# A change to a kernel

A Trainium2 kernel in raw Bass. Each change is traced through the code before it is run; then its result is given, and at the end why.

## The inputs

From the reference program:

~~~python
kernel_name = 'mk_adaln_d2_jaxref_r4_4881b5'
~~~

The reference program's inputs, by name, type and shape:

~~~text
L0_attn_query: float32 [4, 1024, 256]
L0_attn_Wq: float32 [256, 256]
L0_attn_bq: float32 [256]
L0_attn_Wk: float32 [256, 256]
L0_attn_bk: float32 [256]
L0_attn_Wv: float32 [256, 256]
L0_attn_bv: float32 [256]
L0_attn_Wo: float32 [256, 256]
L0_attn_bo: float32 [256]
L0_attn_conv_w: float32 [16, 16, 3]
L0_attn_conv_b: float32 [16]
L0_ffn_W_fc: float32 [1024, 256]
L0_ffn_W_proj: float32 [256, 1024]
L0_c: float32 [4, 256]
L0_wmod: float32 [256, 1536]
L1_attn_Wq: float32 [256, 256]
L1_attn_bq: float32 [256]
L1_attn_Wk: float32 [256, 256]
L1_attn_bk: float32 [256]
L1_attn_Wv: float32 [256, 256]
L1_attn_bv: float32 [256]
L1_attn_Wu: float32 [256, 256]
L1_attn_bu: float32 [256]
L1_attn_Wo: float32 [256, 256]
L1_attn_bo: float32 [256]
L1_attn_scale: float32 [256]
L1_ffn_Wg: float32 [256, 8]
L1_ffn_W1: float32 [8, 256, 512]
L1_ffn_W2: float32 [8, 256, 512]
L1_ffn_W3: float32 [8, 512, 256]
L1_c: float32 [4, 256]
L1_wmod: float32 [256, 1536]
~~~

## The kernel

This version passes the check below. Parts that the changes do not touch are left out, as marked.

~~~python
from contextlib import ExitStack
import numpy as np
import concourse.bass as bass
from concourse import mybir
ALU = mybir.AluOpType
ACT = mybir.ActivationFunctionType
AX = mybir.AxisListType.X
F32 = mybir.dt.float32
F32R = mybir.dt.float32r
F16 = mybir.dt.float16
BF16 = mybir.dt.bfloat16
# ... lines 12 to 17 stand in the diff
    H0, _, KS = conv_w.shape
    D0 = E // H0
    H1, D1 = 8, E // 8
    F = W_fc.shape[0]
    NX, _, HID = W1.shape
    T = S // P
    C = E // P
    FC = F // P
    HC = HID // P
    G = 2
    TG = T // G
    N = S // G
    TILES = H0 * T
    NK = H0 - 1
    NMOD = 6 * E
# ... lines 33 to 39 stand in the diff
    NBK = (TOP * B * S + NX * (BLK - 1)) // BLK
    TRASH = NX * REGION
    ROWS = TRASH + (NBK - TOP * B * S // BLK + 1) * BLK
# ... lines 43 to 48 stand in the diff
            return ctx.enter_context(nc.sbuf_tensor(name, shape, dt))
        def sem(name):
            return ctx.enter_context(nc.semaphore(name))
        ident = sb("ident", [P, P])
# ... lines 53 to 55 left out
        eps_ln = sb("eps_ln", [P, 1])
        WqT0 = sb("WqT0", [P, C, E])
        WkT0 = sb("WkT0", [P, C, E])
        WvT0 = sb("WvT0", [P, C, E])
        WoT0 = sb("WoT0", [P, C, E])
# ... lines 61 to 76 left out
        X = sb("X", [P, T, E])
        MOD = sb("MOD", [P, 2, 6, E])
        Hn = sb("Hn", [P, T, E])
        hT = sb("hT", [P, C, S])
# ... lines 81 to 85 left out
        stats = sb("stats", [P, T, 6])
        mv = sb("mv", [P, T, 2])
        std = sb("std", [P, T])
        rstd = sb("rstd", [P, T])
# ... lines 90 to 96 stand in the diff
        pool_tick = sb("pool_tick", [P, T])
# ... lines 98 to 101 left out
        before = sb("before", [P, P], BF16)
        every = sb("every", [P, P], BF16)
        chosen = sb("chosen", [P, T, NX], BF16)
        place = sb("place", [P, TOP * T], U32)
        place_all = sb("place_all", [P, B, TOP * T])
        weight_all = sb("weight_all", [P, B, TOP * T])
        region = sb("region", [P, NX])
        free_row = sb("free_row", [P, NX])
# ... lines 110 to 116 stand in the diff
            if len(shape) == 1:
                return flat
            if len(shape) == 2:
                return flat.rearrange("p (a b) -> p a b", b=shape[1])
# ... lines 121 to 127 stand in the diff
        stage_mod = [at(26 + 12 * l, C, NMOD) for l in range(2)]
        QT = at(0, C, S)
# ... lines 130 to 134 left out
        A = at(32, T, E)
# ... lines 136 to 138 left out
        Kt_hi = [at(16 + 8 * i, C, S, space=split) for i in range(2)]
        Kt_lo = [at(32 + 8 * i, C, S, space=split) for i in range(2)]
        Kt = [Hn[:, :, :].rearrange("p (c a) e -> p c (a e)", c=C), hT[:, :, :]]
# ... lines 142 to 153 stand in the diff
        kT = [hT[:, 1, i * E:(i + 1) * E].rearrange("p (c n) -> p c n", c=C) for i in range(3)]
        qexps = [at(40 + 4 * i, C, 4, P) for i in range(2)]
# ... lines 156 to 159 left out
        H3 = at(16, T, E)
# ... lines 161 to 192 left out
        bank = [ctx.enter_context(nc.psum_tensor(f"bank{i}", [P, 512], F32)) for i in range(4)]
        score_a = ctx.enter_context(nc.psum_tensor("score_a", [P, 1024], F32))
        score_b = ctx.enter_context(nc.psum_tensor("score_b", [P, 1024], F32))
        scores = [score_a, score_b]
        wide = [score_a[:, 0:512], score_a[:, 512:1024], score_b[:, 0:512], score_b[:, 512:1024]]
# ... lines 198 to 207 left out
        s_modcp = sem("s_modcp")
# ... lines 209 to 215 stand in the diff
        s_std = sem("s_std")
        s_h = sem("s_h")
        s_hT_ps = sem("s_hT_ps")
        s_hT = sem("s_hT")
# ... lines 220 to 224 left out
        s_k0 = sem("s_k0")
# ... lines 226 to 237 left out
        s_att = sem("s_att")
        s_at_ps = sem("s_at_ps")
        s_at = sem("s_at")
# ... lines 241 to 243 left out
        s_fc = sem("s_fc")
# ... lines 245 to 251 stand in the diff
        s_neg = sem("s_neg")
# ... lines 253 to 258 left out
        s_zero = sem("s_zero")
# ... lines 260 to 305 left out
        for i, (_, dst, slot) in enumerate(square_weights):
            blocks = [stage_sq[i][:, oc, ic * P:(ic + 1) * P] for ic in range(C) for oc in range(C)]
            wt_banks.append((blocks, dst[:, :, :] if slot is None else dst[:, :, slot * E:(slot + 1) * E]))
        for ic in range(C):
            for half in range(2):
                blocks = [stage_fc[:, 4 * half + k, ic * P:(ic + 1) * P] for k in range(4)]
                wt_banks.append((blocks, WfcT[:, ic:ic + 1, half * 512:(half + 1) * 512]))
        for pair in range(FC // 2):
            blocks = [stage_proj[:, oc, f * P:(f + 1) * P] for f in (2 * pair, 2 * pair + 1) for oc in range(C)]
# ... lines 315 to 320 stand in the diff
        def _(sp):
            for i, (w, _, _) in enumerate(square_weights):
                sp.dma_start(stage_sq[i], w.rearrange("(o p) i -> p o i", p=P)).then_inc(s_load, 16)
            sp.dma_start(stage_fc, W_fc.rearrange("(o p) i -> p o i", p=P)).then_inc(s_load, 16)
            sp.dma_start(stage_proj, W_proj.rearrange("(o p) i -> p o i", p=P)).then_inc(s_load, 16)
            sp.dma_start(Wg_sb[:, :, :], Wg.rearrange("(c p) x -> p c x", p=P)).then_inc(s_load, 16)
# ... lines 327 to 356 stand in the diff
                    sp.wait_ge(s_w12_lo, 2 * k - 2)
                for i, w in enumerate((W1, W2)):
                    sp.dma_start(W12s[s][:, C * i:C * i + C, :],
                                 w[e].rearrange("(c p) h -> p c h", p=P)).then_inc(s_w12[s], 16)
                return e
            def block_rows(k, s, wait):
                row = sp.value_load(table[0:1, 1, bass.ds(k, 1)], min_val=0, max_val=ROWS - BLK)
# ... lines 364 to 381 left out
            sp.wait_ge(s_modrow, 1)
            for l in range(2):
# ... lines 384 to 402 stand in the diff
            fetch_block(1, 1, False, False)
            for b in range(B - 1):
                sp.dma_start(XF[b], res_dram[b]).then_inc(s_fin_in, 16)
            for b in range(B):
                sp.dma_start(gb_rows[:, b, :],
                             mod_rows_dram[1, b, 5 * E:6 * E].partition_broadcast(P)).then_inc(s_fin_in, 16)
# ... lines 409 to 423 left out
        def _(pool):
# ... lines 425 to 445 left out
            def tick(m):
                return nc.gpsimd.tensor_tensor(pool_tick[:, m:m + 1], ident[:, 0:1], ident[:, 0:1], ALU.mult)
            def convolve_keys(b, h, i):
                for c in range(C):
                    pool.wait_ge(s_ktap, b * (NK * C) + (h - 1) * C + c + 1)
                    tick(0)
                    for t in (1, 2):
                        nc.gpsimd.tensor_scalar(tap, K_raw[:, c, t:t + S], filt_h[i][:, c, t:t + 1], None, ALU.mult)
                        nc.gpsimd.drain()
                        last = nc.gpsimd.tensor_tensor(Kt[i][:, c, :], Kt[i][:, c, :], tap, ALU.add)
                        if t == 2:
                            last.then_inc(s_kt, 1)
                        nc.gpsimd.drain()
# ... lines 459 to 463 left out
            def split_v(b, h, i):
# ... lines 465 to 471 left out
                nc.gpsimd.tensor_tensor(part[2], V_rest, part[1], ALU.subtract).then_inc(s_vhead, 1)
            def prepare_head(b, h, i, ahead):
                split_keys(b, h + 1, 1 - i)
                pool.wait_ge(s_pv, b * TILES + h * T + 1)
                tick(1)
                split_v(b, h + 1, 1 - i)
# ... lines 478 to 497 stand in the diff
                nc.gpsimd.drain()
# ... lines 499 to 541 left out
        def _(pe):
            mm = nc.tensor.matmul
# ... lines 544 to 562 left out
            for i, (blocks, _) in enumerate(wt_banks):
                if i >= 4:
                    pe.wait_ge(s_wt_sb, i - 3)
                for k, blk in enumerate(blocks):
# ... lines 567 to 589 stand in the diff
                    else:
# ... lines 591 to 625 left out
            def attention_head(b, h, i, last_head):
                for qt in range(T):
                    transpose_probs(b, h, qt)
                    if qt + 2 < T:
# ... lines 630 to 635 stand in the diff
                if j < T:
                    if ready is not None:
                        pe.wait_ge(ready, need)
                    if j >= 2:
                        pe.wait_ge(s_at, n + j - 1)
                    for c in range(C):
                        last = nc.tensor.transpose(bank[j % 2][:, c * P:(c + 1) * P], src[:, c * P:(c + 1) * P],
                                                   ident[:, :])
                    last.then_inc(s_at_ps, 1)
            def project_out_mm(b, layer, j, srcT, WoT):
# ... lines 646 to 652 left out
                    last.then_inc(s_op, 1)
# ... lines 654 to 660 stand in the diff
                        pe.wait_ge(s_relu, b * (G * FC) + n - 3)
# ... lines 662 to 664 left out
                    last.then_inc(s_fc, 1)
# ... lines 666 to 672 stand in the diff
                            last = mm(bank[2 + i][:, k * E:(k + 1) * E], hid[:, f, j * P:(j + 1) * P],
# ... lines 674 to 680 stand in the diff
                        pe.wait_ge(s_p1sb, b * T + j - 1)
# ... lines 682 to 726 left out
            def three(dst, w_hi, w_lo, x_hi, x_lo, start, stop):
                mm(dst, w_hi, x_hi, start=start, stop=False)
# ... lines 729 to 748 stand in the diff
                pe.wait_ge(s_xr[s], seen)
# ... lines 750 to 792 left out
            def experts():
# ... lines 794 to 798 left out
                with pe.Fori(1, (NBK - 3) // 2) as pair:
                    for s in range(2):
# ... lines 801 to 809 stand in the diff
                score_tile(b, 0, 0, 0)
                score_tile(b, 0, 0, 1)
                with pe.Fori(0, H0 // 2 - 1) as pair:
                    for i in range(2):
# ... lines 814 to 822 stand in the diff
                    transpose_norm(b, 1, g)
# ... lines 824 to 850 left out
        def _(act):
            def copy(dst, src):
                return nc.scalar.activation(dst, src, ACT.Copy)
# ... lines 854 to 868 left out
            for l in range(2):
                for n in range(3):
                    act.wait_ge(s_modps, 3 * l + n + 1)
                    copy(mod_rows[:, l, n * 512:(n + 1) * 512], wide[n + 1][0:B, :]).then_inc(s_modcp, 1)
            for i, (_, dst) in enumerate(wt_banks):
                act.wait_ge(s_wt_ps, i + 1)
# ... lines 875 to 881 stand in the diff
                roots(b, k, g)
# ... lines 883 to 890 stand in the diff
                copy(filt_h[i][:, :, :], filt[:, :, bass.ds(h, 1), :].rearrange("p c h t -> p c (h t)"))
            def first_tap(h, i, c):
                nc.scalar.activation(Kt[i][:, c, :], K_raw[:, c, 0:S], ACT.Copy,
                                     scale=filt[:, c, bass.ds(h, 1), 0]).then_inc(s_ktap, 1)
            def exponentials(b, h, qt):
                act.wait_ge(s_max, b * TILES + h * T + qt + 1)
                nc.scalar.activation(SC[qt % 2], scores[qt % 2][:, :], ACT.Exp,
                                     bias=exp_bias[:, qt % 2:qt % 2 + 1]).then_inc(s_exp, 1)
# ... lines 899 to 904 stand in the diff
                                             bank[half][:, :], ACT.Copy, scale=PSCALE).then_inc(s_pt_hi, 1)
                    if qt + 1 < T:
# ... lines 907 to 912 stand in the diff
                        if qt < C:
                            first_tap(h + 2, i, qt)
                    if not last_head and 3 <= qt < 3 + C:
                        act.wait_ge(s_kt, b * (NK * C) + h * C + (qt - 3) + 1)
                        keys_hi(b, h + 1, 1 - i, qt - 3)
            def project_out(b, layer, j, srcT):
                n = b * 2 * T + layer * T
                act.wait_ge(s_at_ps, n + j + 1)
                if j >= 2:
                    act.wait_ge((s_op_even, s_op)[j % 2], b * T + layer * (T // 2) + j // 2)
                copy(srcT[j % 2].rearrange("p a b -> p (a b)"), bank[j % 2][:, 0:E]).then_inc(s_at, 1)
            def ffn(b, g):
                for f in range(FC + 1):
                    n = g * FC + f
                    if f < FC:
                        act.wait_ge(s_fc, b * (G * FC) + n + 1)
                        if n >= 2:
                            act.wait_ge(s_hid, b * (G * FC) + n - 1)
                        nc.scalar.activation(relu[n % 2], wide[n % 4], ACT.Relu).then_inc(s_relu, 1)
                    if f > 0:
                        act.wait_ge(s_relu, b * (G * FC) + n)
                        if g == 1 and f == 1:
                            act.wait_ge(s_y, b * 4 + 2)
# ... lines 936 to 944 stand in the diff
                    if k < TG:
                        act.wait_ge(s_p1, b * T + j + 1)
                        copy(T1[:, j, :], scores[j % 2][:, :]).then_inc(s_p1sb, 1)
# ... lines 948 to 1015 left out
            def weigh_first(n):
                act.wait_ge(s_yg[n % RING], 16 * TOP * (n // RING + 1))
                if n >= 2:
# ... lines 1019 to 1029 stand in the diff
                    else:
                        dst, bias = QT[:, oc, g * N:(g + 1) * N], bq_col
                    nc.scalar.activation(dst, wide[u % 4], ACT.Identity, bias=bias[:, oc:oc + 1]).then_inc(s_qk_act, 1)
                nc.scalar.drain()
                for c in range(C):
                    copy(Q_hi[:, c, :], QT[:, c, :]).then_inc(s_q_hi, 1)
                for c in range(C):
                    act.wait_ge(s_k0, b * C + c + 1)
                    keys_hi(b, 0, 0, c)
                filter_head(1, 1)
                nc.scalar.drain()
# ... lines 1041 to 1053 stand in the diff
                    roots(b, 1, g)
# ... lines 1055 to 1082 left out
        def _(dve):
# ... lines 1084 to 1117 left out
            def row(l, m, n):
# ... lines 1119 to 1131 stand in the diff
                V_.drain()
                for j in range(g * TG, (g + 1) * TG):
                    last = V_.bn_aggr(mv[:, j, :], stats[:, j, :])
                last.then_inc(s_var, 1)
                V_.drain()
# ... lines 1137 to 1149 stand in the diff
                    V_.tensor_scalar(Kt[0][:, c, :], K_raw[:, c, 0:S], filt[:, c, 0, 0:1], None, ALU.mult)
# ... lines 1151 to 1158 left out
            def largest(b, h, qt, after=None):
# ... lines 1160 to 1165 left out
                    dve.wait_ge(s_pv, after)
# ... lines 1167 to 1175 stand in the diff
                        last = V_.scalar_tensor_tensor(out=PT_lo[:, ks, :].rearrange("p a b -> p (a b)"),
                                                       in0=bank[half][:, :], scalar=PSCALE,
                                                       in1=PT_hi[:, ks, :].rearrange("p a b -> p (a b)"),
                                                       op0=ALU.mult, op1=ALU.subtract)
                    last.then_inc(s_pt_lo, 1)
                    if qt + 2 < T:
                        largest(b, h, qt + 2, after=t + 1)
                    elif not last_head:
# ... lines 1184 to 1190 stand in the diff
                    V_.reciprocal(row_inv[:, qt, bass.ds(h, 1)], pv[:, 0:1])
                    if last_head:
                        V_.drain()
# ... lines 1194 to 1199 stand in the diff
                    dve.wait_ge(s_op, b * T + layer * (T // 2) + i + 1)
                    V_.tensor_tensor(buf, bank[2 + i % 2][:, :].rearrange("p (k e) -> p k e", k=2),
                                     bias[:, :].unsqueeze(1).to_broadcast([P, 2, E]), ALU.add).then_inc(s_op_used, 1)
                    V_.drain()
                    V_.tensor_tensor(buf, buf, row(layer, 2, 2), ALU.mult)
                    V_.drain()
                    V_.tensor_tensor(X[:, js, :], X[:, js, :], buf, ALU.add)
                    V_.drain()
                    if i % 2 == 1:
# ... lines 1209 to 1225 stand in the diff
            def activate1(b, g):
# ... lines 1227 to 1233 left out
                for k in range(TG):
                    j = g * TG + k
                    V_.scalar_tensor_tensor(out=T1[:, j, 0:2 * E], in0=T1[:, j, 0:2 * E], scalar=0.0, in1=EX[:, k, :],
                                            op0=ALU.max, op1=ALU.add).then_inc(s_elu, 1)
                V_.drain()
# ... lines 1239 to 1245 stand in the diff
                    r = slice(32 * h, 32 * h + 32)
                    last = V_.tensor_copy(qexps[j % 2][r, :, h, :], wide[j % 2][r, 0:E].rearrange("p (c n) -> p c n", c=C))
# ... lines 1248 to 1282 left out
            def router(b):
                L, eq, one1, L2, one2, cmb = gate
# ... lines 1285 to 1317 left out
                V_.tensor_tensor(weight_all[:, bass.ds(b, 1), T:2 * T].rearrange("p a t -> p (a t)"), top[:, 3, :],
# ... lines 1319 to 1328 stand in the diff
                for k, rows in enumerate((eq, cmb)):
# ... lines 1330 to 1421 left out
            def combine(n):
# ... lines 1423 to 1425 left out
                V_.scalar_tensor_tensor(out=y, in0=y, scalar=weight_all[:, b, T + j:T + j + 1], in1=weighed[n % 2],
                                        op0=ALU.mult, op1=ALU.add)
                V_.drain()
# ... lines 1429 to 1437 stand in the diff
                V_.drain()
# ... lines 1439 to 1443 left out
                for c in range(C):
                    dve.wait_ge(s_kt_hi, b * (H0 * C) + c + 1)
                    V_.tensor_tensor(Kt_lo[0][:, c, :], Kt[0][:, c, :], Kt_hi[0][:, c, :].bitcast(F32),
                                     ALU.subtract).then_inc(s_kt_lo, 1)
                for u in range(8, 12):
                    j = 2 * (u - 8)
# ... lines 1450 to 1461 stand in the diff
                    norm(b, 2, g)
                for g in range(G):
# ... lines 1464 to 1485 left out
def kernel(**inputs):
# ... lines 1487 to 1492 left out
    for name in _INS:
        a = _np.ascontiguousarray(inputs[name])
        arrays[f"in_{name}_dram"] = a
        args.append(nc.dram_tensor(f"in_{name}_dram", a.shape, _mybir.dt.from_np(a.dtype), kind="ExternalInput").ap())
    for i, (shape, dtype) in enumerate(_OUTS):
        dt = _mybir.dt.from_np(_np.dtype(dtype))
        args.append(nc.dram_tensor(f"out_{i}_dram", shape, dt, kind="ExternalOutput").ap())
# ... lines 1500 to 1503 left out
~~~

## The check

Each version is built for the chip and then run in the instruction-level simulator with its race detector on. The run must end, and the outputs must be finite and agree with the reference within bounds. A version can fail by a data race, a semaphore race, a deadlock, NaN or inf, wrong values, a read of memory that it has not written, or a refusal by the build. The simulator fills memory that was never written with NaN and refuses most reads of bytes that still belong to an earlier tile.

## Change 1, to the kernel above

~~~diff
--- before.py
+++ after.py
@@ -12,6 +12,25 @@
 U32 = mybir.dt.uint32
 I32 = mybir.dt.int32
 P = 128
+def spike_levels(steps, beta, threshold):
+    def spikes(y):
+        mem, n = np.float32(0), 0
+        for _ in range(steps):
+            reset = np.float32(mem - threshold > 0)
+            mem = np.float32(np.float32(np.float32(beta * mem) + y) - np.float32(reset * threshold))
+            n += int(mem - threshold > 0)
+        return n
+    levels = []
+    for k in range(1, steps + 1):
+        lo, hi = (int(np.array([v], np.float32).view(np.int32)[0]) for v in (0.0, 2.0 * float(threshold)))
+        while hi - lo > 1:
+            mid = (lo + hi) // 2
+            if spikes(np.array([mid], np.int32).view(np.float32)[0]) < k:
+                lo = mid
+            else:
+                hi = mid
+        levels.append(float(np.array([lo], np.int32).view(np.float32)[0]))
+    return levels
 def adaln_two_layer_kernel(nc, query, Wq0, bq0, Wk0, bk0, Wv0, bv0, Wo0, bo0, conv_w, conv_b, W_fc, W_proj, c0, wmod0,
                            Wq1, bq1, Wk1, bk1, Wv1, bv1, Wu1, bu1, Wo1, bo1, scale1, Wg, W1, W2, W3, c1, wmod1, out):
     B, S, E = query.shape
@@ -33,7 +52,8 @@
     VP = 3
     VW = 1 + VP * D0
     PSCALE = float(2 ** 15)
-    NLN = 4
+    NLN = 3
+    STEPS, BETA, THRESHOLD = 5, np.float32(0.9), np.float32(1.0)
     TOP = 2
     BLK = 2 * P
     REGION = B * S + BLK
@@ -43,6 +63,7 @@
     mod_rows_dram = nc.dram_tensor("mod_rows_scratch", (2, B, NMOD), F32, kind="Internal").ap()
     routed_dram = nc.dram_tensor("routed_rows_scratch", (ROWS, E), F32, kind="Internal").ap()
     expert_dram = nc.dram_tensor("expert_rows_scratch", (NBK * BLK, E), F32, kind="Internal").ap()
+    heads_dram = nc.dram_tensor("heads_scratch", (B, S, E), F32, kind="Internal").ap()
     resid_dram = nc.dram_tensor("residual_scratch", (B, S, E), F32, kind="Internal").ap()
     with ExitStack() as ctx:
         def sb(name, shape, dt=F32):
@@ -90,7 +111,6 @@
         V_head = [sb(f"V_head{i}", [P, T, VW], BF16) for i in range(2)]
         exp_bias = sb("exp_bias", [P, 2])
         row_inv = sb("row_inv", [P, T, H0])
-        x_next1 = sb("x_next1", [P, 2, 2 * E])
         KV = [sb(f"KV{i}", [P, C, P]) for i in range(2)]
         kv_new = sb("kv_new", [P, C, P])
         V_rest = kv_new[:, 0, :].rearrange("p (t d) -> p t d", d=D0)
@@ -110,7 +130,9 @@
         count = sb("count", [P, NBK])
         KB = 256
         work = sb("work", [P, 52 * KB + 16])
-        split = sb("split", [P, 64 * KB], F32R)
+        with nc.sbuf_tensor("split", [P, 64 * KB], F32R) as split:
+            pass
+        arena = sb("arena", [P, 64 * KB])
         def at(kib, *shape, space=work):
             n = int(np.prod(shape))
             flat = space[:, int(kib * KB):int(kib * KB) + n]
@@ -121,7 +143,10 @@
             if len(shape) == 3:
                 return flat.rearrange("p (a b c) -> p a b c", b=shape[1], c=shape[2])
             raise ValueError(shape)
-        X_next = [at(48 + 1 / 16, 2, 2 * E), x_next1[:, :, :]]
+        MODA = MOD[:, :, :, :].rearrange("p l m e -> p (l m) e")[:, 0:2 * (B + 1), :].rearrange(
+            "p (b m) e -> p b m e", m=2)
+        h0 = at(0, T, E)
+        levels = spike_levels(STEPS, BETA, THRESHOLD)
         stage_sq = [at(2 * i, C, E) for i in range(9)]
         stage_fc = at(18, FC, E)
         stage_proj = hT[:, :, :]
@@ -142,12 +167,10 @@
         AT = [at(28 + i, C, P) for i in range(2)]
         prod = at(30, 2, E)
         hid = at(0, FC, N)
-        neg = at(16, TG, E)
-        Y = at(20, TG, E)
-        leak = at(24, TG, E)
         cnt = at(28, TG * E // 2).bitcast(BF16).rearrange("p (t e) -> p t e", e=E)
         relu = [at(32 + 2 * i, N) for i in range(2)]
         gained = at(36, TG, E)
+        AL = at(0, T, E, space=arena)
         T1 = at(0, T, 4 * E)
         EX = at(32, TG, 2 * E)
         qT = [hT[:, 0, i * E:(i + 1) * E].rearrange("p (c n) -> p c n", c=C) for i in range(3)]
@@ -209,7 +232,15 @@
         s_modrow = sem("s_modrow")
         s_modst = sem("s_modst")
         s_const = sem("s_const")
-        s_next = sem("s_next")
+        s_moda = sem("s_moda")
+        s_md = sem("s_md")
+        s_al = sem("s_al")
+        s_afree = sem("s_afree")
+        s_var0 = sem("s_var0")
+        s_std0 = sem("s_std0")
+        s_h0 = sem("s_h0")
+        s_hT0_ps = sem("s_hT0_ps")
+        s_hT0 = sem("s_hT0")
         s_x = sem("s_x")
         s_out = sem("s_out")
         s_var = sem("s_var")
@@ -245,7 +276,7 @@
         s_relu = sem("s_relu")
         s_hid = sem("s_hid")
         s_y = sem("s_y")
-        s_ysb = sem("s_ysb")
+        s_spk = sem("s_spk")
         s_p1 = sem("s_p1")
         s_p1sb = sem("s_p1sb")
         s_t1 = sem("s_t1")
@@ -315,6 +346,7 @@
             wt_banks.append((blocks, WprojT[:, 2 * pair:2 * pair + 2, :]))
         x_dram = query.rearrange("b (t p) e -> b p t e", p=P)
         out_dram = out.rearrange("b (t p) e -> b p t e", p=P)
+        a_dram = heads_dram.rearrange("b (t p) e -> b p t e", p=P)
         res_dram = resid_dram.rearrange("b (t p) e -> b p t e", p=P)
         block = ctx.enter_context(nc.Block())
         @block.sync
@@ -327,30 +359,32 @@
             def load_batch(b, g):
                 tiles = slice(g * TG, (g + 1) * TG)
                 sp.dma_start(X[:, tiles, :], x_dram[b, :, tiles, :]).then_inc(s_x, 16)
-            def load_mod(b, l, landed):
+            def load_mod(b, l):
                 sp.dma_start(MOD[:, l, :, :].rearrange("p m e -> p (m e)"),
-                             mod_rows_dram[l, b, :].partition_broadcast(P)).then_inc(landed, 16)
-            def load_next(b):
+                             mod_rows_dram[l, b, :].partition_broadcast(P)).then_inc(s_md, 16)
+            def attention_batch(b):
+                sp.wait_ge(s_h0, 2 * (b + 1))
                 for g in range(G):
-                    for a in range(2):
-                        first = g * TG + 2 * a
-                        sp.dma_start(X_next[g][:, a, :].rearrange("p (k e) -> p k e", k=2),
-                                     x_dram[b, :, first:first + 2, :]).then_inc(s_next, 16)
-            def batch(b, last_batch):
-                if not last_batch:
-                    sp.wait_ge(s_h, b * (NLN * G) + 2)
-                    load_next(b + 1)
-                    sp.wait_ge(s_h, b * (NLN * G) + 6)
-                    load_mod(b + 1, 0, s_next)
+                    load_batch((b + 1) % B, g)
+                sp.wait_ge(s_att, (b + 1) * T)
+                sp.dma_start(a_dram[b], A[:, :, :]).then_inc(s_afree, 16)
+            def load_heads(b):
+                sp.dma_start(AL, a_dram[b]).then_inc(s_al, 16)
+            def batch(b):
+                if b < B - 1:
+                    sp.wait_ge(s_at, b * 2 * T + T)
+                    load_heads(b + 1)
+                    sp.wait_ge(s_h, b * (NLN * G) + 4)
+                    load_mod(b + 1, 0)
                     for g in range(G):
                         tiles = slice(g * TG, (g + 1) * TG)
-                        sp.wait_ge(s_h, b * (NLN * G) + 7 + g)
+                        sp.wait_ge(s_h, b * (NLN * G) + 5 + g)
                         sp.dma_start(res_dram[b, :, tiles, :], X[:, tiles, :]).then_inc(s_xres, 16)
+                    load_mod(b + 1, 1)
                     sp.wait_ge(s_xres, (b + 1) * G * 16)
                     sp.wait_ge(s_scat, (b + 1) * TOP * T * 16)
                     for g in range(G):
                         load_batch(b + 1, g)
-                    load_mod(b + 1, 1, s_x)
             def block_weights(k, s, wait):
                 e = sp.value_load(table[0:1, 0, bass.ds(k, 1)], min_val=0, max_val=NX - 1)
                 if wait:
@@ -384,19 +418,25 @@
                 sp.dma_start(mod_rows_dram[l], mod_rows[:, l, :]).then_inc(s_modst, 16)
             sp.wait_ge(s_modst, 32)
             sp.wait_ge(s_wt_sb, len(wt_banks))
-            load_next(0)
-            load_mod(0, 0, s_next)
             for g in range(G):
                 load_batch(0, g)
-            load_mod(0, 1, s_x)
+            for b in range(B + 1):
+                sp.dma_start(MODA[:, b, :, :].rearrange("p m e -> p (m e)"),
+                             mod_rows_dram[0, b % B, 0:2 * E].partition_broadcast(P)).then_inc(s_moda, 16)
             sp.wait_ge(s_ident, 1)
             for x in range(NX + 1):
                 first, rows = x * REGION, REGION if x < NX else ROWS - TRASH
                 sp.dma_start(routed_dram[first:first + rows, :].rearrange("(p k) e -> p k e", p=P),
                              blank.unsqueeze(1).to_broadcast([P, rows // P, E])).then_inc(s_blank, 16)
-            with sp.Fori(0, B - 1) as b:
-                batch(b, False)
-            batch(B - 1, True)
+            for b in range(B):
+                attention_batch(b)
+            sp.wait_ge(s_h0, 2 * (B + 1))
+            for l in range(2):
+                load_mod(0, l)
+            sp.wait_ge(s_afree, 16 * (B + 1))
+            load_heads(0)
+            for b in range(B):
+                batch(b)
             sp.wait_ge(s_scat, B * TOP * T * 16)
             sp.wait_ge(s_table1, 1)
             fetch_block(0, 0, False, False)
@@ -478,20 +518,20 @@
                 if ahead:
                     convolve_keys(b, h + 2, i)
             with pool.Fori(0, B) as b:
-                pool.wait_ge(s_k0, (b + 1) * C)
-                convolve_keys(b, 1, 1)
                 pool.wait_ge(s_v, b * 4 + 4)
                 tick(1)
                 split_v(b, 0, 0)
+                convolve_keys(b, 1, 1)
                 with pool.Fori(0, H0 // 2 - 1) as pair:
                     for i in range(2):
                         prepare_head(b, pair * 2 + i, i, True)
                 prepare_head(b, H0 - 2, 0, False)
-                nc.gpsimd.drain()
-                for i in range(2):
-                    last = nc.gpsimd.memset(qexps[i], 0.0)
-                nc.gpsimd.drain()
-                tick(3).then_inc(s_zero, 1)
+            nc.gpsimd.drain()
+            for i in range(2):
+                nc.gpsimd.memset(qexps[i], 0.0)
+            nc.gpsimd.drain()
+            tick(3).then_inc(s_zero, 1)
+            with pool.Fori(0, B) as b:
                 for j in range(T):
                     pool.wait_ge(s_p1sb, b * T + j + 1)
                     nc.gpsimd.tensor_tensor(T1[:, j, :], T1[:, j, :], bqkvu_row[:, :], ALU.add).then_inc(s_t1, 1)
@@ -567,23 +607,32 @@
                     last = nc.tensor.transpose(bank[i % 4][:, k * P:(k + 1) * P], blk, ident[:, :])
                 last.then_inc(s_wt_ps, 1)
             def transpose_norm(b, k, g):
+                n = b * (NLN * G) + (k - 1) * G
                 for c in range(C):
-                    pe.wait_ge(s_h, b * (NLN * G) + k * G + g + 1)
+                    pe.wait_ge(s_h, n + g + 1)
                     if g == 1:
-                        pe.wait_ge(s_hT, b * (NLN * G * C) + (k * G) * C + c + 1)
+                        pe.wait_ge(s_hT, n * C + c + 1)
                     for j in range(TG):
-                        src = (Hn, Hn, Hn, H3)[k]
+                        src = (Hn, Hn, H3)[k - 1]
                         last = nc.tensor.transpose(bank[c][:, j * P:(j + 1) * P],
                                                    src[:, g * TG + j, c * P:(c + 1) * P], ident[:, :])
                     last.then_inc(s_hT_ps, 1)
+            def transpose_first(seen, g):
+                pe.wait_ge(s_h0, seen + g + 1)
+                for c in range(C):
+                    for j in range(TG):
+                        last = nc.tensor.transpose(wide[2 * g + c][:, j * P:(j + 1) * P],
+                                                   h0[:, g * TG + j, c * P:(c + 1) * P], ident[:, :])
+                    last.then_inc(s_hT0_ps, 1)
             def project_qkv(b):
-                pe.wait_ge(s_hT, b * 16 + 4)
                 for u in range(12):
-                    if u >= 4:
+                    if u < 4:
+                        pe.wait_ge(s_hT0, b * 4 + 2 + 2 * (u // 2))
+                    else:
                         pe.wait_ge(s_qk_act, b * 8 + u - 3)
                     dst = wide[u % 4]
                     if u < 8:
-                        w, oc, g = (WkT0, WqT0)[u // 4], (u % 4) // 2, u % 2
+                        w, oc, g = (WkT0, WqT0)[u // 4], u % 2, (u % 4) // 2
                         for c in range(C):
                             last = mm(dst, w[:, c, oc * P:(oc + 1) * P], hT[:, c, g * N:(g + 1) * N],
                                       start=(c == 0), stop=(c == C - 1))
@@ -630,6 +679,8 @@
                         score_tile(b, h, i, qt + 2)
                     elif not last_head:
                         score_tile(b, h + 1, 1 - i, qt + 2 - T)
+                    else:
+                        transpose_first(b * G + G, qt + 2 - T)
                     times_v(b, h, i, qt)
             def project_out(b, layer, j, src, srcT, WoT, ready, need):
                 n = b * 2 * T + layer * T
@@ -654,7 +705,7 @@
                 else:
                     last.then_inc(s_op_even, 1)
             def ffn(b, g):
-                pe.wait_ge(s_hT, b * 16 + 4 + 2 * g + 2)
+                pe.wait_ge(s_hT, b * 12 + 2 * g + 2)
                 for f in range(FC):
                     n = g * FC + f
                     if n >= 4:
@@ -666,7 +717,7 @@
                 pe.wait_ge(s_hid, b * (G * FC) + (g + 1) * FC)
                 for i in range(2):
                     if g == 1:
-                        pe.wait_ge(s_ysb, b * 4 + i + 1)
+                        pe.wait_ge(s_spk, b * 4 + i + 1)
                     for k in range(2):
                         j = 2 * i + k
                         for f in range(FC):
@@ -674,7 +725,7 @@
                                       WprojT[:, f, :], start=(f == 0), stop=(f == FC - 1))
                     last.then_inc(s_y, 1)
             def project1(b, g):
-                pe.wait_ge(s_hT, b * 16 + 8 + 2 * g + 2)
+                pe.wait_ge(s_hT, b * 12 + 4 + 2 * g + 2)
                 for k in range(TG):
                     j = g * TG + k
                     if j >= 2:
@@ -729,20 +780,20 @@
                 mm(dst, w_hi, x_lo, start=False, stop=False)
                 return mm(dst, w_lo, x_hi, start=False, stop=stop)
             def route(b):
-                pe.wait_ge(s_hT, b * 16 + 16)
+                pe.wait_ge(s_hT, b * 12 + 12)
                 for j in range(T):
                     for c in range(C):
                         last = mm(bank[2][:, j * NX:(j + 1) * NX], hT[:, c, j * P:(j + 1) * P], Wg_sb[:, c, :],
                                   start=(c == 0), stop=(c == C - 1))
                 last.then_inc(s_logit, 1)
                 pe.wait_ge(s_onehot, b + 1)
-                mm(bank[3][:, 0:T * NX], before[:, :], chosen[:, :, :].rearrange("p t x -> p (t x)"),
+                mm(score_b[:, 0:T * NX], before[:, :], chosen[:, :, :].rearrange("p t x -> p (t x)"),
                    start=True, stop=False)
                 for j in range(T - 1):
-                    mm(bank[3][:, (j + 1) * NX:T * NX].rearrange("p (t x) -> p t x", x=NX), every[:, :],
+                    mm(score_b[:, (j + 1) * NX:T * NX].rearrange("p (t x) -> p t x", x=NX), every[:, :],
                        chosen[:, j:j + 1, :].to_broadcast([P, T - 1 - j, NX]), start=False, stop=(j == T - 2))
                 for j in range(T):
-                    last = mm(bank[3][:, T * NX:(T + 1) * NX], every[:, :], chosen[:, j, :],
+                    last = mm(score_b[:, T * NX:(T + 1) * NX], every[:, :], chosen[:, j, :],
                               start=(j == 0), stop=(j == T - 1))
                 last.then_inc(s_rank, 1)
             def block_rows(k, s, seen, reused):
@@ -801,9 +852,9 @@
                         expert_block(pair * 2 + s, s, pair * 16 + 16 * (s + 1), 2, False)
                 for k in range(NBK - 3, NBK):
                     expert_block(k, k % 2, 16 * ((k + 1) // 2 + 1), 2, k == NBK - 1)
+            for g in range(G):
+                transpose_first(0, g)
             with pe.Fori(0, B) as b:
-                for g in range(G):
-                    transpose_norm(b, 0, g)
                 project_qkv(b)
                 pe.wait_ge(s_q_lo, (b + 1) * C)
                 pe.wait_ge(s_v, b * 4 + 4)
@@ -814,9 +865,10 @@
                         attention_head(b, pair * 2 + i, i, False)
                 attention_head(b, H0 - 2, 0, False)
                 attention_head(b, H0 - 1, 1, True)
+            with pe.Fori(0, B) as b:
                 for j in range(T + 1):
                     if j < T:
-                        project_out(b, 0, j, A[:, j, :], AT, WoT0, s_att, (b + 1) * T)
+                        project_out(b, 0, j, AL[:, j, :], AT, WoT0, s_al, b * 16 + 16)
                     if j > 0:
                         project_out_mm(b, 0, j - 1, AT, WoT0)
                 for g in range(G):
@@ -875,7 +927,7 @@
                 copy(dst, bank[i % 4][:, :].rearrange("p (a b) -> p a b", a=dst.shape[1])).then_inc(s_wt_sb, 1)
             act.wait_ge(s_table, 16 * NTABLE)
             def roots(b, k, g):
-                act.wait_ge(s_var, b * (NLN * G) + k * G + g + 1)
+                act.wait_ge(s_var, b * (NLN * G) + (k - 1) * G + g + 1)
                 nc.scalar.activation(std[:, g * TG:(g + 1) * TG], mv[:, g * TG:(g + 1) * TG, 1], ACT.Sqrt,
                                      bias=eps_ln[:, 0:1]).then_inc(s_std, 1)
             def norm(b, k, g):
@@ -883,8 +935,15 @@
                 features_out(b, k, g)
             def features_out(b, k, g):
                 for c in range(C):
-                    act.wait_ge(s_hT_ps, b * (NLN * G * C) + (k * G + g) * C + c + 1)
+                    act.wait_ge(s_hT_ps, b * (NLN * G * C) + ((k - 1) * G + g) * C + c + 1)
                     copy(hT[:, c, g * N:(g + 1) * N], bank[c][:, :]).then_inc(s_hT, 1)
+            def first_roots(seen):
+                act.wait_ge(s_var0, seen)
+                nc.scalar.activation(std[:, :], mv[:, :, 1], ACT.Sqrt, bias=eps_ln[:, 0:1]).then_inc(s_std0, 1)
+            def first_features(seen, g):
+                for c in range(C):
+                    act.wait_ge(s_hT0_ps, seen + g * C + c + 1)
+                    copy(hT[:, c, g * N:(g + 1) * N], wide[2 * g + c]).then_inc(s_hT0, 1)
             def keys_hi(b, h, i, c):
                 copy(Kt_hi[i][:, c, :], Kt[i][:, c, :]).then_inc(s_kt_hi, 1)
             def filter_head(h, i):
@@ -899,6 +958,8 @@
             def attention_head(b, h, i, ahead, last_head):
                 for qt in range(T):
                     t = b * TILES + h * T + qt
+                    if last_head and qt == T - 1:
+                        first_features(b * (G * C) + G * C, 0)
                     for half in range(2):
                         act.wait_ge(s_tr, t * 2 + half + 1)
                         nc.scalar.activation(PT_hi[:, 4 * half:4 * half + 4, :].rearrange("p a b -> p (a b)"),
@@ -907,6 +968,10 @@
                         exponentials(b, h, qt + 1)
                     elif not last_head:
                         exponentials(b, h + 1, 0)
+                    else:
+                        first_features(b * (G * C) + G * C, 1)
+                    if last_head and qt == 0:
+                        first_roots(b + 2)
                     if ahead:
                         if qt == 0:
                             filter_head(h + 2, i)
@@ -936,9 +1001,6 @@
                         nc.scalar.activation(hid[:, f - 1, :], relu[(n - 1) % 2], ACT.Square).then_inc(s_hid, 1)
                 if g == 1:
                     roots(b, 2, 0)
-                for i in range(2):
-                    act.wait_ge(s_y, b * 4 + g * 2 + i + 1)
-                    copy(Y[:, 2 * i:2 * i + 2, :].rearrange("p a b -> p (a b)"), bank[2 + i][:, :]).then_inc(s_ysb, 1)
             def activate1(b, g):
                 for k in range(TG + 1):
                     j = g * TG + k
@@ -1019,11 +1081,12 @@
                     act.wait_ge(s_fin, n - 1)
                 nc.scalar.activation(weighed[n % 2], Yg[:, TOP * (n % RING), :], ACT.Copy,
                                      scale=weight_all[:, n // T, n % T:n % T + 1]).then_inc(s_half, 1)
+            first_roots(1)
+            for g in range(G):
+                first_features(0, g)
             with act.Fori(0, B) as b:
-                for g in range(G):
-                    norm(b, 0, g)
                 for u in range(8):
-                    oc, g = (u % 4) // 2, u % 2
+                    oc, g = u % 2, (u % 4) // 2
                     act.wait_ge(s_qkv_ps, b * 12 + u + 1)
                     if u < 4:
                         dst, bias = K_raw[:, oc, 1 + g * N:1 + (g + 1) * N], bk_col
@@ -1041,13 +1104,13 @@
                 act.wait_ge(s_qkv_ps, b * 12 + 12)
                 for c in range(C):
                     first_tap(1, 1, c)
-                act.wait_ge(s_x, b * 48 + 48)
                 exponentials(b, 0, 0)
                 with act.Fori(0, H0 // 2 - 1) as pair:
                     for i in range(2):
                         attention_head(b, pair * 2 + i, i, True, False)
                 attention_head(b, H0 - 2, 0, False, False)
                 attention_head(b, H0 - 1, 1, False, True)
+            with act.Fori(0, B) as b:
                 for j in range(T):
                     project_out(b, 0, j, AT)
                 for g in range(G):
@@ -1119,13 +1182,9 @@
                 return MOD[:, l, m:m + 1, :].to_broadcast([P, n, E])
             def norm(b, k, g):
                 l, m = k // 2, 3 * (k % 2)
-                dst = H3 if k == NLN - 1 else Hn
+                dst = H3 if k == NLN else Hn
                 js = slice(g * TG, (g + 1) * TG)
-                if k == 0:
-                    dve.wait_ge(s_next, b * 80 + 80)
                 def x(j):
-                    if k == 0:
-                        return X_next[g][:, j % TG // 2, (j % 2) * E:(j % 2 + 1) * E]
                     return X[:, j, :]
                 for j in range(g * TG, (g + 1) * TG):
                     V_.bn_stats(stats[:, j, :], x(j))
@@ -1137,13 +1196,40 @@
                 for j in range(g * TG, (g + 1) * TG):
                     V_.scalar_tensor_tensor(out=Hn[:, j, :], in0=x(j), scalar=mv[:, j, 0:1],
                                             in1=MOD[:, l, m + 1, :], op0=ALU.subtract, op1=ALU.mult)
-                dve.wait_ge(s_std, b * (NLN * G) + k * G + g + 1)
+                dve.wait_ge(s_std, b * (NLN * G) + (k - 1) * G + g + 1)
                 V_.reciprocal(rstd[:, js], std[:, js])
                 V_.drain()
                 for j in range(g * TG, (g + 1) * TG):
                     last = V_.scalar_tensor_tensor(out=dst[:, j, :], in0=Hn[:, j, :], scalar=rstd[:, j:j + 1],
                                                    in1=MOD[:, l, m, :], op0=ALU.mult, op1=ALU.add)
                 last.then_inc(s_h, 1)
+            def first_centre(b, j):
+                return V_.scalar_tensor_tensor(out=h0[:, j, :], in0=X[:, j, :], scalar=mv[:, j, 0:1],
+                                               in1=MODA[:, bass.ds(b, 1), 1, :].rearrange("p a e -> p (a e)"),
+                                               op0=ALU.subtract, op1=ALU.mult)
+            def first_scale(b, j):
+                return V_.scalar_tensor_tensor(out=h0[:, j, :], in0=h0[:, j, :], scalar=rstd[:, j:j + 1],
+                                               in1=MODA[:, bass.ds(b, 1), 0, :].rearrange("p a e -> p (a e)"),
+                                               op0=ALU.mult, op1=ALU.add)
+            def first_norm():
+                dve.wait_ge(s_x, 32)
+                dve.wait_ge(s_moda, 16 * (B + 1))
+                for j in range(T):
+                    V_.bn_stats(stats[:, j, :], X[:, j, :])
+                V_.drain()
+                for j in range(T):
+                    last = V_.bn_aggr(mv[:, j, :], stats[:, j, :])
+                last.then_inc(s_var0, 1)
+                V_.drain()
+                for j in range(T):
+                    first_centre(0, j)
+                dve.wait_ge(s_std0, 1)
+                V_.reciprocal(rstd[:, :], std[:, :]).then_inc(s_afree, 16)
+                V_.drain()
+                for j in range(T):
+                    last = first_scale(0, j)
+                    if j % TG == TG - 1:
+                        last.then_inc(s_h0, 1)
             def convolve_first_head(b):
                 dve.wait_ge(s_qk_act, b * 8 + 4)
                 for c in range(C):
@@ -1167,9 +1253,13 @@
                 V_.scalar_tensor_tensor(out=exp_bias[:, i:i + 1], in0=neg_max, scalar=convb_row[:, bass.ds(h, 1)],
                                         in1=convb_row[:, bass.ds(h, 1)], op0=ALU.subtract,
                                         op1=ALU.add).then_inc(s_max, 1)
-            def attention_head(b, h, last_head):
+            def attention_head(b, h, last_head, next_stats=False):
                 for qt in range(T):
                     t = b * TILES + h * T + qt
+                    if next_stats:
+                        if qt == 0:
+                            dve.wait_ge(s_x, b * 32 + 64)
+                        V_.bn_stats(stats[:, qt, :], X[:, qt, :])
                     for half in range(2):
                         dve.wait_ge(s_pt_hi, t * 2 + half + 1)
                         ks = slice(4 * half, 4 * half + 4)
@@ -1184,7 +1274,10 @@
                         largest(b, h + 1, qt + 2 - T, after=t + 1)
                     else:
                         dve.wait_ge(s_pv, t + 1)
-                        V_.memset(exp_bias[:, qt % 2:qt % 2 + 1], 0.0)
+                    if next_stats:
+                        last = V_.bn_aggr(mv[:, qt, :], stats[:, qt, :])
+                        if qt == T - 1:
+                            last.then_inc(s_var0, 1)
                     pv = bank[2 + qt % 2]
                     V_.reduce_sum(A[:, qt, bass.ds(h * D0, D0)],
                                   pv[:, 1:VW].rearrange("p (v d) -> p d v", v=VP), AX)
@@ -1194,6 +1287,18 @@
                         heads = A[:, qt, :].rearrange("p (h d) -> p h d", d=D0)
                         V_.tensor_tensor(heads, heads, row_inv[:, qt, :].unsqueeze(2).to_broadcast([P, H0, D0]),
                                          ALU.mult).then_inc(s_att, 1)
+                        if qt < 2:
+                            for j in range(TG * qt, TG * qt + TG):
+                                first_centre(b + 1, j)
+                        elif qt < 6:
+                            if qt == 2:
+                                dve.wait_ge(s_std0, b + 2)
+                                V_.reciprocal(rstd[:, :], std[:, :])
+                                V_.drain()
+                            for j in (2 * qt - 4, 2 * qt - 3):
+                                last = first_scale(b + 1, j)
+                            if qt % 2 == 1:
+                                last.then_inc(s_h0, 1)
             def project_out(b, layer, buf, bias):
                 for i in range(T // 2):
                     js = slice(2 * i, 2 * i + 2)
@@ -1209,17 +1314,19 @@
                         norm(b, 2 * layer + 1, i // 2)
             def spikes(b, g):
                 js = slice(g * TG, (g + 1) * TG)
-                dve.wait_ge(s_ysb, b * 4 + g * 2 + 2)
-                V_.tensor_scalar(cnt, Y, 1.0, None, ALU.is_gt)
-                for step in range(4):
-                    old, unit, fires = (Y, 1.0, ALU.is_gt) if step == 0 else (neg, -1.0, ALU.is_lt)
-                    V_.scalar_tensor_tensor(out=leak, in0=old, scalar=0.9 * unit, in1=Y, op0=ALU.mult, op1=ALU.add)
-                    V_.drain()
-                    V_.scalar_tensor_tensor(out=neg, in0=old, scalar=unit, in1=leak, op0=fires, op1=ALU.subtract)
-                    V_.drain()
-                    V_.scalar_tensor_tensor(out=cnt, in0=neg, scalar=-1.0, in1=cnt, op0=ALU.is_lt, op1=ALU.add)
-                V_.drain()
-                V_.scalar_tensor_tensor(out=gained, in0=cnt, scalar=0.2, in1=row(0, 5, TG), op0=ALU.mult, op1=ALU.mult)
+                for i in range(2):
+                    dve.wait_ge(s_y, b * 4 + g * 2 + i + 1)
+                    y = bank[2 + i][:, :]
+                    fired = cnt[:, 2 * i:2 * i + 2, :].rearrange("p t e -> p (t e)")
+                    V_.tensor_scalar(fired, y, levels[0], None, ALU.is_gt)
+                    for level in levels[1:]:
+                        V_.drain()
+                        last = V_.scalar_tensor_tensor(out=fired, in0=y, scalar=level, in1=fired,
+                                                       op0=ALU.is_gt, op1=ALU.add)
+                    last.then_inc(s_spk, 1)
+                V_.drain()
+                V_.scalar_tensor_tensor(out=gained, in0=cnt, scalar=1.0 / STEPS, in1=row(0, 5, TG),
+                                        op0=ALU.mult, op1=ALU.mult)
                 V_.drain()
                 V_.tensor_tensor(X[:, js, :], X[:, js, :], gained, ALU.add)
                 V_.drain()
@@ -1239,7 +1346,7 @@
             def spread(b, j):
                 dve.wait_ge(s_qkT, b * T + j + 1)
                 if j == 0:
-                    dve.wait_ge(s_zero, b + 1)
+                    dve.wait_ge(s_zero, 1)
                 if j >= 2:
                     dve.wait_ge(s_en, (b * T + j - 1) * C)
                 for h in range(4):
@@ -1319,10 +1426,10 @@
                                  top[:, 6, :], ALU.mult)
                 V_.reciprocal(weight_all[:, bass.ds(b, 1), 0:T].rearrange("p a t -> p (a t)"), top[:, 5, :])
                 dve.wait_ge(s_rank, b + 1)
-                V_.tensor_tensor(L, bank[3][:, 0:T * NX].rearrange("p (t x) -> p t x", x=NX),
+                V_.tensor_tensor(L, score_b[:, 0:T * NX].rearrange("p (t x) -> p t x", x=NX),
                                  free_row[:, :].unsqueeze(1).to_broadcast([P, T, NX]), ALU.add)
                 V_.drain()
-                V_.tensor_tensor(free_row[:, :], free_row[:, :], bank[3][:, T * NX:(T + 1) * NX], ALU.add)
+                V_.tensor_tensor(free_row[:, :], free_row[:, :], score_b[:, T * NX:(T + 1) * NX], ALU.add)
                 V_.tensor_tensor(eq, L, one1, ALU.mult)
                 V_.tensor_tensor(cmb, L, one2, ALU.mult)
                 V_.drain()
@@ -1429,9 +1536,8 @@
                 V_.tensor_tensor(y, y, gb_rows[:, b, :], ALU.mult)
                 V_.drain()
                 V_.tensor_tensor(XF[b][:, j, :], XF[b][:, j, :], y, ALU.add).then_inc(s_fin, 1)
+            first_norm()
             with dve.Fori(0, B) as b:
-                for g in range(G):
-                    norm(b, 0, g)
                 for i in range(C):
                     for edge in (0, S + 1):
                         V_.memset(K_raw[:, i, edge:edge + 1], 0.0)
@@ -1450,12 +1556,16 @@
                     dve.wait_ge(s_qkv_ps, b * 12 + u + 1)
                     V_.tensor_tensor(V[:, j:j + 2, :], wide[u % 4].rearrange("p (k e) -> p k e", k=2),
                                      bv_row[:, :].unsqueeze(1).to_broadcast([P, 2, E]), ALU.add).then_inc(s_v, 1)
+                dve.wait_ge(s_afree, b * 16 + 16)
                 largest(b, 0, 0)
                 largest(b, 0, 1)
-                with dve.Fori(0, H0 - 1) as h:
+                with dve.Fori(0, H0 - 2) as h:
                     attention_head(b, h, False)
+                attention_head(b, H0 - 2, False, True)
                 attention_head(b, H0 - 1, True)
-                dve.wait_ge(s_x, b * 48 + 48)
+            with dve.Fori(0, B) as b:
+                dve.wait_ge(s_x, b * 32 + 32 * (B + 1))
+                dve.wait_ge(s_md, b * 32 + 32)
                 project_out(b, 0, prod, bo0_row)
                 for g in range(G):
                     spikes(b, g)
~~~

### Trace

1. The hunks in order.
- `spike_levels`, `NLN = 3`, `STEPS` 5, and DRAM `heads_dram`.
- `x_next1` goes. `split` is allocated, closed, and `arena` of the same size follows. `MODA` (over MOD), `h0` (work 0–8 KiB) and `AL` (arena 0–8 KiB) are new; neg, Y and leak go.
- New semaphores s_moda, s_md, s_al, s_afree, s_var0, s_std0, s_h0, s_hT0_ps, s_hT0, s_spk; s_next and s_ysb go.
- SP: attention loads and the `a_dram` store, then `batch(b)` with `load_heads`.
- Pool: `split_v` goes before `convolve_keys`, the s_k0 wait goes, and qexps are zeroed once.
- PE: `transpose_first` into `wide`, qkv order changed, rank moves from bank[3] to score_b, two loops.
- Act: `first_roots` and `first_features`, Y copies and the s_x wait removed.
- DVE: `first_norm`, next-batch norm inside heads 6 and 7, threshold spikes from PSUM, two loops.

2. Counts use E = 256, S = 1024, T = 8, C = 2, G = 2, H0 = 8, in line with the offsets and `b * 16 + 4`. Per batch the second loop raises s_h by 6 and s_hT by 12. `transpose_norm` with k = 1, 2, 3 waits on 12b + 4(k-1) + c + 1 for g = 1; `ffn` on 12b+2g+2, `project1` on 12b+4+2g+2, `route` on 12b+12. All agree.

3. X in the first loop. `load_batch(0, g)` gives s_x 32, which `first_norm` takes. `attention_batch(0)` waits s_h0 ≥ 2 and loads batch 1 (64); head 6 waits `b * 32 + 64`. Is X overwritten while DVE reads it? The next load waits s_h0 ≥ 4, raised by the last `first_scale` after every `first_centre`. The last trip reloads batch 0, giving 32(B+1), which is the second loop's first wait. Ordered.

4. MODA has B+1 entries of two rows inside MOD's 12 rows; s_moda counts 16(B+1). Row 1 is the factor, row 0 the addend, as in `norm`. `load_mod(0, l)` overwrites them after s_h0 ≥ 2(B+1), the last reader. In `batch`, layer 0's reload waits s_h 6b+4: `norm(b, 2, 1)` is done, with both `row(0, 5, TG)` reads before it. Layer 1's follows 6b+6. s_md's wait is 32b+32 for two DMAs each. Closed.

5. s_afree takes 16 from DVE's `reciprocal` and 16 per A store. DVE waits 16 at b = 0 (its own increment), 32 at b = 1 (store 0 landed) before A is rewritten. Can another increment satisfy it early? Store b follows `s_att >= (b+1)*T`, so no. The Trainium skill's overview says compute semaphores step by 1, and its DMA page says a DMA semaphore must be 0 at first DMA use; this one steps by 16 on VectorE and then serves a DMA. The totals remain exact and no printed line shows a check refusing them; this is a residual build risk.

6. split and arena. `split` is closed before `arena` of equal bytes opens, so a stack-like allocator gives both the same address. This allows a plain F32 DMA into bytes otherwise typed F32R. If addresses coincide, does AL overwrite live Kt or Q halves? `load_heads(0)` waits s_afree 16(B+1), which follows the last s_att and thus every score. If they did not coincide, space would be the issue; the allocator's code is not printed. Later `load_heads(b+1)` waits s_at 16b+8: Act copied all eight transposes of AL, so PE has read it.

7. `h0` shares 0–8 KiB with QT. DVE writes it in head 7, after scores that wait s_q_lo. Act rewrites QT only after s_qkv_ps u = 4, and PE transposed h0 before that. At the start the staged weights lie there; s_x comes after SP's s_wt_sb wait.

8. Next-batch norm in heads 6 and 7. bn_stats(qt), then PT_lo work and `largest`, then bn_aggr(qt); eight tiles by the end of head 6, s_var0 = b+2. The drains inside `largest` are left out, but its reduce result feeds `exp_bias`. Act takes `first_roots(b + 2)` at head 7, qt 0. DVE centres tiles 0–7 at qt 0 and 1, reciprocates at qt 2 with a drain, and scales pairs at qt 2..5, s_h0 at 3 and 5. The per-qt `V_.drain()` of the last head separates centre from scale.

9. PE at head 7, qt 6: `transpose_first(b*G+G, 0)` waits s_h0 2b+3 (DVE qt 3), writes score_a, whose scores for qt 6 feed the probabilities just transposed. At qt 7 group 1 writes score_b, s_h0 2b+4 (DVE qt 5). DVE needs only PV of qt 5, so no cycle appears. Act reads group 0 at its qt 7 start, already issued by PE at qt 6, and group 1 after PT_hi(7). Act's hT write overlaps Kt[1]: head 7 uses Kt_hi/Kt_lo, made from it earlier. Good.

10. `project_qkv`: u = 0, 1 wait s_hT0 4b+2 (wide 0 and 1 drained, token half 0); u = 2, 3 wait 4b+4. The new (oc, g) is the same on Act and PE. u = 4 waits s_qk_act 8b+1. No PSUM overlap.

11. Pool lost its s_k0 wait. Act waits each s_k0 before `keys_hi`, then raises s_ktap by `first_tap`; `convolve_keys` waits s_ktap, so the order stays. `split_v` followed by `convolve_keys` is also the order in `prepare_head`. Zeroing qexps once suffices for printed users: relu, EX and gained stay in 32–40 KiB, `spread` writes only diagonal blocks. Other users of 40–48 are left out.

12. Spikes. y is one PSUM input, fired is SBUF bf16 with counts to 5, exact. s_spk gives 2 per group; PE for g = 1 waits 4b+i+1, so bank 2+i is read before reuse. Are counts monotone in y? Hand boundaries for 0.9, 1.0: 0.244 (1), 0.464 (2), 0.686 (3), 0.906 (4), 1.084 (5); at intermediate timing changes such as 0.526, 0.738, 1.0, 1.053, the count is the same on both sides. All lie below 2. The values agree with the stepped code.

13. Rank in score_b: PE could otherwise reach bank[3] in the next batch's `project_out_mm` while DVE still reads it. score_b is next written by `ffn`, which needs s_hT after DVE's later norm. bank[2] logits are covered by s_onehot. H3 and the scatter: T1 and hid of batch b+1 follow DVE's s_x wait, which SP gates by s_scat; AT at 28–30 KiB lies clear of H3, and PE's in-order transposes cover its reuse.

14. Weighing: no certain fault is found. The riskiest new access is the DMA into AL over split's bytes, closed by `sp.wait_ge(s_afree, 16 * (B + 1))`. What remains is the builder's view of the closed `split` handle and of the 16-step on VectorE. A pass is forecast.

Verdict before the run: it passes the check (chance of passing: 75 in 100).

### Result

The version passed the check. It also gave the right result on a Trainium2 chip.

## Why change 1 passed

A near version failed with a data race:

~~~text
PsumBankConflict: PSUM bank conflict (core 0): PE WRITE(bank3) and the earlier DVE READ(bank3) both use PSUM bank 3, partitions 0-31, and nothing orders them: the earlier instruction is DVE instruction #3697 and engine PE is only synchronized with DVE instructions through #3691.
Prior Instruction I-7051 : DVE TensorTensor out=[dt.float32@free_row_set:[[8, 128], [1, 8]]] in=[dt.float32@free_row_set:[[8, 128], [1, 8]], dt.float32@bank3_set+64:[[512, 128], [1, 8]]] op=AluOpType.add 
[cut]
~~~

From that version to this one:

~~~diff
--- before.py
+++ after.py
@@ -788,11 +788,11 @@
                 last.then_inc(s_logit, 1)
                 pe.wait_ge(s_onehot, b + 1)
-                mm(bank[3][:, 0:T * NX], before[:, :], chosen[:, :, :].rearrange("p t x -> p (t x)"),
+                mm(score_b[:, 0:T * NX], before[:, :], chosen[:, :, :].rearrange("p t x -> p (t x)"),
                    start=True, stop=False)
                 for j in range(T - 1):
-                    mm(bank[3][:, (j + 1) * NX:T * NX].rearrange("p (t x) -> p t x", x=NX), every[:, :],
+                    mm(score_b[:, (j + 1) * NX:T * NX].rearrange("p (t x) -> p t x", x=NX), every[:, :],
                        chosen[:, j:j + 1, :].to_broadcast([P, T - 1 - j, NX]), start=False, stop=(j == T - 2))
                 for j in range(T):
-                    last = mm(bank[3][:, T * NX:(T + 1) * NX], every[:, :], chosen[:, j, :],
+                    last = mm(score_b[:, T * NX:(T + 1) * NX], every[:, :], chosen[:, j, :],
                               start=(j == 0), stop=(j == T - 1))
                 last.then_inc(s_rank, 1)
@@ -1427,8 +1427,8 @@
                 V_.reciprocal(weight_all[:, bass.ds(b, 1), 0:T].rearrange("p a t -> p (a t)"), top[:, 5, :])
                 dve.wait_ge(s_rank, b + 1)
-                V_.tensor_tensor(L, bank[3][:, 0:T * NX].rearrange("p (t x) -> p t x", x=NX),
+                V_.tensor_tensor(L, score_b[:, 0:T * NX].rearrange("p (t x) -> p t x", x=NX),
                                  free_row[:, :].unsqueeze(1).to_broadcast([P, T, NX]), ALU.add)
                 V_.drain()
-                V_.tensor_tensor(free_row[:, :], free_row[:, :], bank[3][:, T * NX:(T + 1) * NX], ALU.add)
+                V_.tensor_tensor(free_row[:, :], free_row[:, :], score_b[:, T * NX:(T + 1) * NX], ALU.add)
                 V_.tensor_tensor(eq, L, one1, ALU.mult)
                 V_.tensor_tensor(cmb, L, one2, ALU.mult)
~~~

The weakest place is PE's first write after the router once a batch no longer opens with attention. The rule is from the Trainium skill's PSUM page, and the message enforces it: two engines must not touch one bank and quadrant unordered.

In the near version DVE's last router read is `V_.tensor_tensor(free_row[:, :], free_row[:, :], bank[3][:, T * NX:(T + 1) * NX], ALU.add)`, the instruction the message names. PE knew DVE only through #3691, and that read is #3697. The PE side is cut; likely it is the next batch's `project_out_mm`, fed by `s_al` and Act's `s_at`, whose heads are loaded early.

In the kernel before the change, bank 3 was safe across batches: the new batch began with `transpose_norm(b, 0, g)`, which waited on `s_h` from a DVE norm later than that read.

Now the counts go to `score_b[:, 0:T * NX]` and `score_b[:, T * NX:(T + 1) * NX]`, and DVE reads them there. The next PE write to score_b is that of `ffn` (its matmul lines are left out, but Act reads their output at `wide[n % 4]`), behind `pe.wait_ge(s_hT, b * 12 + 2 * g + 2)`. That count needs PE transposes that wait on `s_h`, raised by DVE in the new batch after the router's reads and several drains.

The trace in hindsight. Step 13 decided it: it named bank[3], `project_out_mm` and the `s_hT` chain that frees score_b.

Step 2 is false in "H0 = 8". `V_rest` rearranges 128 columns by `d=D0`, and with T = 8 tiles that makes D0 16; `D0 = E // H0` with E = 256 then gives H0 = 16. So "heads 6 and 7" in steps 1 and 8, "head 6" in step 3, and "head 7" in steps 7 and 9 are heads 14 and 15. No wait changes.

The result settles the doubts of steps 5 and 6: the 16-step on `s_afree` and the closed `split` handle were accepted. Step 6 on the allocator, and parts of steps 8 and 11, rested on left-out lines.

To carry over. When a loop is split so that other work no longer separates two batches, find for each PSUM bank the last reader of one batch and the first PE write of the next, and check that a wait still joins them.
